# A change to a kernel

A Trainium2 kernel in raw Bass. Each change is traced through the code before it is run; then its result is given, and at the end why.

## The inputs

From the reference program:

~~~python
kernel_name = 'mk_macaron_d1_jaxref_r4_7565a8'
_drawn_inputs = setup_inputs
def setup_inputs(seed: int=0):
    np.random.seed(seed)
    _w = jnp.asarray
    def _L0_attn_setup():
        import jax, jax.numpy as jnp
        import numpy as np
        B, T, C, H = (2, 512, 256, 16)
        key = jax.random.key(seed)
        ks = jax.random.split(key, 6)
        x = jax.random.normal(ks[0], (B, T, C), dtype=jnp.float32)
        wq = jax.random.normal(ks[1], (C, H * 3), dtype=jnp.float32) * C ** (-0.5)
        wk = jax.random.normal(ks[2], (C, H * 3), dtype=jnp.float32) * C ** (-0.5)
        wv = jax.random.normal(ks[3], (C, C), dtype=jnp.float32) * C ** (-0.5)
        wo = jax.random.normal(ks[4], (C, C), dtype=jnp.float32) * C ** (-0.5)
        dirs = jax.random.normal(ks[5], (H, 3), dtype=jnp.float32)
        head_dirs = dirs / jnp.linalg.norm(dirs, axis=1, keepdims=True)
        scale = jnp.full((1,), 1.0 / np.sqrt(3.0), dtype=jnp.float32)
        return {'x': x, 'wq': wq, 'wk': wk, 'wv': wv, 'wo': wo, 'head_dirs': head_dirs, 'scale': scale}
    _L0_attn_in = _L0_attn_setup()
    def _L0_ffn_setup():
        import jax, jax.numpy as jnp
        import numpy as np
        DIM = 256
        HIDDEN = 768
        SCALE = 1.0 / 127.0
        def _dequant(w_int, dtype):
            return w_int.astype(dtype) * jnp.asarray(SCALE, dtype)
        key = jax.random.key(seed)
        k_x, k_g, k_u, k_d = jax.random.split(key, 4)
        x = jax.random.normal(k_x, (4, 512, DIM), dtype=jnp.float32)
        w_gate = jax.random.randint(k_g, (HIDDEN, DIM), -127, 128, dtype=jnp.int32)
        w_up = jax.random.randint(k_u, (HIDDEN, DIM), -127, 128, dtype=jnp.int32)
        w_down = jax.random.randint(k_d, (DIM, HIDDEN), -127, 128, dtype=jnp.int32)
        return {'x': x, 'w_gate': w_gate, 'w_up': w_up, 'w_down': w_down}
    _L0_ffn_in = _L0_ffn_setup()
    _d = {'L0_attn_x': _L0_attn_in['x'], 'L0_attn_wq': _L0_attn_in['wq'], 'L0_attn_wk': _L0_attn_in['wk'], 'L0_attn_wv': _L0_attn_in['wv'], 'L0_attn_wo': _L0_attn_in['wo'], 'L0_attn_head_dirs': _L0_attn_in['head_dirs'], 'L0_attn_scale': _L0_attn_in['scale'], 'L0_ffn_w_gate': _L0_ffn_in['w_gate'], 'L0_ffn_w_up': _L0_ffn_in['w_up'], 'L0_ffn_w_down': _L0_ffn_in['w_down']}
    _x0 = _d['L0_attn_x']
    _d['L0_attn_x'] = jax.random.normal(jax.random.fold_in(jax.random.key(seed), 1), (8, 1024, 256), dtype=_x0.dtype)
    del _x0
    return _d
def setup_inputs(seed=0):
    import zlib
    import numpy as np
    out = dict(_drawn_inputs(seed))
    spreads = {}
    factors = {'L0_attn_wq': 8.0,
     'L0_attn_wk': 8.0,
     'L0_attn_wv': 8.0,
     'L0_attn_wo': 8.0,
     'L0_attn_head_dirs': 8.0}
    for name, (base, spread) in spreads.items():
        noise = np.random.default_rng([zlib.crc32(name.encode()), seed]).standard_normal(out[name].shape)
        drawn = base * np.exp(spread * noise) if base else spread * noise
        out[name] = jnp.asarray(drawn.astype(out[name].dtype))
    for name, factor in factors.items():
        out[name] = (out[name] * factor).astype(out[name].dtype)
    return out
~~~

## The kernel

This version passes the check below. Parts that the changes do not touch are left out, as marked.

~~~python
import math
from contextlib import ExitStack
import concourse.bass as bass
from concourse import mybir
F32 = mybir.dt.float32
F32R = mybir.dt.float32r
BF16 = mybir.dt.bfloat16
I32 = mybir.dt.int32
ALU = mybir.AluOpType
ACT = mybir.ActivationFunctionType
AX_X = mybir.AxisListType.X
P = 128
CHUNK = 512
TPC = CHUNK // P
EPS = 1e-5
W_SCALE = 1.0 / 127.0
EXACT_MAX = 2048.0
MASKED = -1.0e30
SBUF_BASE = 16512
KEPT = 6528
LATE_INVERSE, LATE_PRODUCTS, LATE_OUTPUTS, LATE_ADDS = (0, 4), ((0, 2), (1, 0)), ((0, 4), (1, 1)), ((0, 5), (1, 2))
class Buffers:
    pass
class Layout:
    def __init__(self, nc, offset):
        self.nc, self.offset = nc, offset
    def skip(self, size):
        self.offset += size
        return self.offset - size
    def sb(self, name, shape, dt):
        size = math.prod(shape[1:]) * (2 if dt == BF16 else 4)
        at = self.skip((size + 31) // 32 * 32)
        return self.nc.alloc_sbuf_tensor_at(name, shape, dt, offset=at)
def ffn_buffers(nc, ctx, g, tag, lay, x_hi, x_lo, xn, w_lo, h_hi, h_lo):
    f = Buffers()
    f.tag = tag
# ... lines 37 to 43 left out
    def sem(name):
        return ctx.enter_context(nc.semaphore(f"{tag}_{name}"))
    f.int_loaded = [sem(f"int_loaded{n}") for n in range(3)]
# ... lines 47 to 50 left out
    f.xn_done, f.xt_done, f.xhi_done, f.xlo_done = (sem(n) for n in ("xn_done", "xt_done", "xhi_done", "xlo_done"))
# ... lines 52 to 56 left out
def ffn_stage(nc, ctx, g, f, w_gate, w_up, w_down, x_in, x_out, hooks):
    C = w_gate.shape[0]
    HID = w_gate.shape[1]
    KC = C // P
    MH = HID // P
    T = g.x.shape[1]
    NCH = T // TPC
    OUT_SCALE = 0.5 * W_SCALE * W_SCALE
# ... lines 65 to 67 left out
    NW = KC * HID
    w_hi, w_lo, w_f32 = g.w_hi, f.w_lo, g.w_f32
    w_ints = (w_f32 if first_ffn else f.w_loaded)[:, :].bitcast(I32)
    gate_up, xt_ps, y_ps = g.gate_up, g.xt_ps, g.y_ps
    x_hi, x_lo, xn, h_hi, h_lo, act_sb, h_sb = f.x_hi, f.x_lo, f.xn, f.h_hi, f.h_lo, f.act_sb, f.h_sb
    stats, mv, var_eps, rstd = f.stats, f.mv, f.var_eps, f.rstd
    int_loaded, hi_done, f32_done, lo_done = f.int_loaded, f.hi_done, f.f32_done, f.lo_done
    x_loaded, stats_done, mv_done, vareps_done, rstd_done = (
        f.x_loaded, f.stats_done, f.mv_done, f.vareps_done, f.rstd_done)
    xn_done, xt_done, xhi_done, xlo_done = f.xn_done, f.xt_done, f.xhi_done, f.xlo_done
    gate_done, up_done, act_done, h_done = f.gate_done, f.up_done, f.act_done, f.h_done
    hhi_done, hlo_done, y_done, x_done, x_stored = f.hhi_done, f.hlo_done, f.y_done, f.x_done, f.x_stored
    max_done, above_done, sum_done = f.max_done, f.above_done, f.sum_done
    parts = [slice(n * NW, (n + 1) * NW) for n in range(3)]
    def view(w, n):
        k = KC if n < 2 else MH
        return w[:, n * NW:(n + 1) * NW].rearrange("p (k n) -> p k n", k=k)
    def tiles(c):
        return x[:, c * TPC:(c + 1) * TPC, :]
    def half(c, n):
        return x[:, c * TPC + 2 * n:c * TPC + 2 * n + 2, :]
    def tile(c, i):
        return x[:, c * TPC + i, :]
    def wait(eng, semaphore, value):
        if value > 0:
            eng.wait_ge(semaphore, value)
    block = ctx.enter_context(nc.Block())
    @block.sync
    def _(sp):
        def load_weight(n):
            w = (w_gate, w_up, w_down)[n]
            sp.dma_start(w_ints[:, parts[n]].rearrange("p (k n) -> p k n", k=w.shape[0] // P),
                         w.rearrange("(k p) n -> p k n", p=P)).then_inc(int_loaded[n], 16)
        if first_ffn:
            for c in range(NCH):
                wait(sp, x_loaded[c % 2], c // 2 * 16)
                sp.dma_start(tiles(c), x_in[:, c * TPC:(c + 1) * TPC, :]).then_inc(x_loaded[c % 2], 16)
                if c == 0:
                    for n in range(3):
                        load_weight(n)
        else:
            for n in range(3):
                load_weight(n)
        hooks.sync(sp)
        if x_out is not None:
            for c in range(NCH):
                sp.wait_ge(x_done, (c + 1) * 2)
                sp.dma_start(x_out[:, c * TPC:(c + 1) * TPC, :], tiles(c)).then_inc(x_stored[c % 2], 16)
            for p in range(2):
                sp.wait_ge(x_stored[p], NCH // 2 * 16)
    @block.gpsimd
    def _(pool):
        hook = hooks.gpsimd(pool)
        def rstd_of(c):
            pool.wait_ge(mv_done, c + 1 - made)
            nc.gpsimd.tensor_tensor(var_eps[:, :], mv[:, :, 1], g.eps[:, 0:TPC], ALU.add).then_inc(vareps_done, 1)
            pool.wait_ge(vareps_done, c + 1 - made)
            nc.gpsimd.tensor_tensor(rstd[:, :], var_eps[:, :], g.neg_half[:, 0:TPC],
                                    ALU.pow).then_inc(rstd_done, 1)
        def step(c):
            if c + 1 < NCH:
                rstd_of(c + 1)
            for m in range(MH):
                n = c * MH + m
                pool.wait_ge(h_done, n + 1)
                pool.wait_ge(hhi_done, n + 1)
                wait(pool, y_done, (c - 1) * 2)
                nc.gpsimd.tensor_tensor(h_lo[c % 2][:, m, :], h_sb[:, m % 3, :], h_hi[c % 2][:, m, :],
                                        ALU.subtract).then_inc(hlo_done, 1)
                hook(c, m)
        if first_ffn:
            pool.wait_ge(g.consts_done, g.N_CONSTS)
            rstd_of(0)
        pool.wait_ge(g.flag_done, 1)
        has_low = pool.value_load(g.flag[0:1, 0:1], min_val=0, max_val=1 << 30)
        with pool.If(has_low > 0):
            for n in range(3):
                if first_ffn:
                    pool.wait_ge(hi_done, n + 1)
                    source = w_f32
                else:
                    pool.wait_ge(int_loaded[n], 16)
                    nc.gpsimd.tensor_copy(f.w_loaded[:, parts[n]], w_ints[:, parts[n]]).then_inc(f32_done, 1)
                    pool.wait_ge(f32_done, n + 1)
                    source = f.w_loaded
                nc.gpsimd.tensor_tensor(w_lo[:, parts[n]], source[:, parts[n]], w_hi[:, parts[n]],
                                        ALU.subtract).then_inc(lo_done, 1)
        for c in range(NCH):
            step(c)
        hook(NCH, 0)
    @block.scalar
    def _(act):
        hook = hooks.scalar(act)
        def split_x(c):
            for kc in range(KC):
                act.wait_ge(xt_done, (c - made) * KC + kc + 1)
                nc.scalar.copy(x_hi[c % 2][:, kc, :], xt_ps[:, kc, :]).then_inc(xhi_done, 1)
        def step(c):
            def h_high(m):
                n = c * MH + m
                act.wait_ge(h_done, n + 1)
                wait(act, y_done, (c - 1) * 2)
                nc.scalar.copy(h_hi[c % 2][:, m, :], h_sb[:, m % 3, :]).then_inc(hhi_done, 1)
            for m in range(MH):
                n = c * MH + m
                act.wait_ge(gate_done, n + 1)
                wait(act, h_done, n - 2)
                nc.scalar.activation(act_sb[:, m % 3, :], gate_up[:, m % 2, 0, :], ACT.Silu,
                                     scale=W_SCALE).then_inc(act_done, 1)
                if m >= 1:
                    h_high(m - 1)
                if m == 4 and c + 1 < NCH:
                    split_x(c + 1)
                hook(c, m)
            h_high(MH - 1)
        def f32_weight(n):
            act.wait_ge(int_loaded[n], 16)
            nc.scalar.copy(w_f32[:, parts[n]], w_ints[:, parts[n]]).then_inc(f32_done, 1)
        def high_weight(n):
            act.wait_ge(f32_done, n + 1)
            nc.scalar.copy(w_hi[:, parts[n]], w_f32[:, parts[n]]).then_inc(hi_done, 1)
        if first_ffn:
            f32_weight(0)
            high_weight(0)
            f32_weight(1)
            f32_weight(2)
            split_x(0)
            high_weight(1)
            high_weight(2)
        hook(-1, 0)
        for c in range(NCH):
            step(c)
    @block.vector
    def _(dve):
        hook = hooks.vector(dve)
        def ln_stats(c):
            if first_ffn:
                dve.wait_ge(x_loaded[c % 2], c // 2 * 16 + 16)
            for i in range(TPC):
                last = nc.vector.bn_stats(stats[:, i, :], tile(c, i))
            last.then_inc(stats_done, 1)
        def ln_gather():
            for i in range(TPC):
                last = nc.vector.bn_aggr(mv[:, i, :], stats[:, i, :])
            last.then_inc(mv_done, 1)
        def ln_norm(c):
            dve.wait_ge(rstd_done, c + 1 - made)
            wait(dve, xt_done, (c - made) * KC)
            for i in range(TPC):
                last = nc.vector.tensor_scalar(xn[:, i, :], tile(c, i), mv[:, i, 0:1], rstd[:, i:i + 1],
                                               ALU.subtract, ALU.mult)
            last.then_inc(xn_done, 1)
        def split_x(c):
            for kc in range(KC):
                dve.wait_ge(xhi_done, (c - made) * KC + kc + 1)
                nc.vector.tensor_tensor(x_lo[c % 2][:, kc, :], xt_ps[:, kc, :], x_hi[c % 2][:, kc, :],
                                        ALU.subtract).then_inc(xlo_done, 1)
        def residual(c, n):
            dve.wait_ge(y_done, c * 2 + n + 1)
            nc.vector.scalar_tensor_tensor(out=half(c, n), in0=y_ps[:, n, :, :], scalar=OUT_SCALE,
                                           in1=half(c, n), op0=ALU.mult, op1=ALU.add).then_inc(x_done, 1)
        def step(c):
            def up(m):
                n = c * MH + m
                dve.wait_ge(act_done, n + 1)
                dve.wait_ge(up_done, n + 1)
                wait(dve, hlo_done, n - 2)
                nc.vector.tensor_tensor(h_sb[:, m % 3, :], act_sb[:, m % 3, :], gate_up[:, m % 2, 1, :],
                                        ALU.mult).then_inc(h_done, 1)
            for m in range(MH):
                if m == 0 and c + 1 < NCH:
                    ln_stats(c + 1)
# ... lines 240 to 251 left out
        def largest_integer(n):
            dve.wait_ge(f32_done, n + 1)
            nc.vector.tensor_reduce(g.int_max[:, n:n + 1], w_f32[:, parts[n]], AX_X, ALU.max,
                                    apply_absolute_value=True).then_inc(max_done, 1)
# ... lines 256 to 272 left out
    def _(pe):
        hook = hooks.tensor(pe)
        def transpose_x(c):
            pe.wait_ge(xn_done, c + 1 - made)
            wait(pe, xlo_done, c * KC)
            hooks.free_xt(pe, c)
            for kc in range(KC):
                for i in range(TPC):
                    last = nc.tensor.transpose(xt_ps[:, kc, i * P:(i + 1) * P],
                                               xn[:, i, kc * P:(kc + 1) * P], g.ident[:, :])
                last.then_inc(xt_done, 1)
        def products(n, m, moving_hi, moving_lo, exact):
            for kc in range(KC):
                s = slice(m * P, (m + 1) * P)
                yield view(w_hi, n)[:, kc, s], moving_hi[:, kc, :]
                yield view(w_hi, n)[:, kc, s], moving_lo[:, kc, :]
                if not exact:
                    yield view(w_lo, n)[:, kc, s], moving_hi[:, kc, :]
                    yield view(w_lo, n)[:, kc, s], moving_lo[:, kc, :]
        def stage(exact):
            def down(c, i):
                if i == 0:
                    pe.wait_ge(hlo_done, (c + 1) * MH)
                    hooks.free_y(pe, c)
                if i % 2 == 0:
# ... lines 298 to 311 left out
            def step(c):
                pe.wait_ge(xlo_done, (c + 1) * KC)
                if c == 0 and not exact:
                    pe.wait_ge(lo_done, 3)
# ... lines 316 to 350 left out
HPG = 4
ROWS = 32
HD3 = 3
PARTS = 3
PROBS = 4
BANKS = 7
ROW_MAX = HD3 * PARTS * PARTS
ROW_ALL = ROW_MAX + PARTS
SIDE = {"MT": (230, "act", 477), "XT": (440, "act", 477), "QK": (860, "dve", 400), "V": (860, "act", 260),
        "WO": (860, "dve", 340)}
def columns(pieces):
    return sum(n for _, _, n, _ in pieces)
SEQ_PARTS = 4
class Clocks:
    SWITCH, READ, FREE = 97.0, 300.0, 110.0
    QUEUE = {"SAVE": (1900.0, 2000.0), "LK": (450.0, 2700.0), "LQ": (400.0, 2200.0), "NM": (2850.0, 1400.0),
             "OW": (500.0, 2200.0), "OR": (660.0, 2200.0), "SR": (500.0, 3000.0), "IW": (500.0, 1200.0),
             "IR": (700.0, 4000.0)}
    SMALL = (0.0, 598.25, 74.53, 368.65, -286.80)
    HUNGRY, WAITED, SINGLE, LAG, IN_MODE, TURN = 1.91, 1.84, 206.64, 3703.07, -261.99, 164.23
    def __init__(self):
        self.free = {"pe": 0.0, "act": 0.0, "dve": 0.0, "pool": 0.0, "sp": 0.0}
        self.bank = [0.0] * BANKS
        self.done = {}
        self.later = []
        self.mode = None
    def move(self, kind, ready):
        busy, landing = self.QUEUE[kind]
        self.free["sp"] = max(self.free["sp"], ready) + busy
        return self.free["sp"] + landing
    def read(self, engine, start, busy):
        self.free[engine] = max(self.free[engine], start) + busy
        return self.free[engine]
    def switch(self, mode):
        return self.SWITCH if self.mode not in (None, mode) else 0.0
    def multiply(self, mode, busy, after=0.0):
        start = max(self.free["pe"], after) + self.switch(mode)
        self.mode = mode
        self.free["pe"] = start + busy
        return self.free["pe"]
    def banks_at(self, k):
        return sorted(self.bank)[k - 1] + self.FREE if k else 0.0
    def take_bank(self):
        n = min(range(BANKS), key=lambda k: self.bank[k])
        self.bank[n] = 1e18
        return n
def attention_plan(NT, NG):
# ... lines 398 to 409 left out
    early = len([1 for u in exp_units if u[0] == 0])
    first_half = len([1 for u in max_units if u[0] == 0])
    NE, NM = len(exp_units), len(max_units)
    def group(n):
        return n // NG, n % NG
    def side_work(s):
        return {0: [("STAT", 1, 0), ("AGGR", 1, 0), ("NORM", 1, 0)] + [("WO", -1, n) for n in range(per)] +
                   [("XT", 1, 0, 0), ("XT", 1, 0, 1), ("QK", 1, 0), ("QK", 1, 1), ("STAT", 1, 1), ("AGGR", 1, 1)],
                1: [("V", 1, n) for n in range(per)] +
                   [("NORM", 1, 1), ("XT", 1, 1, 0), ("XT", 1, 1, 1), ("QK", 1, 2), ("QK", 1, 3)],
                2: [("WO", -1, n) for n in range(per, NT)] + [("V", 1, n) for n in range(per, NT)]}.get(s, [])
    def at_unit(s, u):
        return {(0, 4): [("VA", 0, NG - 1)], (3, 4): [("VA", 1, 0)], (3, 5): [("VA", 1, 1)],
                (3, 6): [("VA", 1, 2)]}.get((s, u), [])
    c = Clocks()
    done = c.done
    def seen(*key):
        return done.get(key, 0.0)
    def unit_of(e):
        return exp_units[e[3]] if e[0] == "S" else max_units[e[3]]
    def burst_times(members):
        masks, tiles = 0.0, [0.0] * HPG
        for e in members:
            _, pieces, masked = unit_of(e)
            masks += 55 * len(masked)
            tiles[e[4]] += sum(max(0.417 * n, 91.0) for _, _, n, _ in pieces) + 10
        return max(tiles), masks
# ... lines 437 to 455 left out
    def after(t, *e):
        c.later.append((t, e))
# ... lines 458 to 500 left out
    def stage(s):
# ... lines 502 to 519 left out
        def exps(e):
            return max(seen("S", e[2], e[3], j) for j in range(HPG)) + c.FREE
        def side_ready(e):
            before = {"XT": ("NORM", *e[2:3]), "WO": ("ON", e[2] // per, NG // 2 - 1),
                      "QK": ("XT", e[2] // 2, 1), "V": ("XT", e[2] // per, 1)}[e[0]]
            return seen(*before) + c.FREE
        def usable_scores(now):
            if not scores:
                return []
            u = scores[0][0]
            if values and u >= (values[0][3] + PROBS if values[0][2] == s else PROBS - 1):
                return []
            if u in (0, early) and seen("NM", s, int(u > 0)) > now + 50:
                return []
            return [x for x in scores[:HPG] if x[0] == u]
# ... lines 535 to 557 left out
        while scores or maxima or values or work or turns:
# ... lines 559 to 646 left out
            else:
# ... lines 648 to 651 left out
                spent += busy if choice == "side" else 0.0
                d = c.bank[n] = c.read(engine, t + c.READ + (300 if e[0] == "QK" else 0), reader)
                done[(e[0], *e[2:])] = d
                if e[0] == "QK":
                    done["P", e[2]] = c.read("pool", d + 150, 1200)
                    if e[2] == SEQ_PARTS - 1:
# ... lines 658 to 661 left out
                    out.append((("NM", *e[1:]), ()))
        return out
    done["MM", 0, 1], done["NM", 0, 1] = 1.0, 1e17
    for s in range(3 * NG):
        stage(s % NG)
    body = [e for s in range(NG) for e in stage(s)]
    turn = iter(range(1 << 30))
    def lines(events):
        return [(e, tuple(next(turn) % BANKS for _ in users(e))) for e in events]
    def users(e):
        return e[2] if e[0] == "B" else (e,) if e[0] in SIDE else ()
    def bursts(half):
        return [("B", 1, tuple(("max", 1, 0, u, j, u * HPG + j) for j in range(HPG)))
                for u in (range(first_half) if half == 0 else range(first_half, NM))]
    early_work = {(2, 0): [("FOLD", 1)],
                  (14, 1): [("STAT", 1, 0), ("AGGR", 1, 0)], (14, 4): [("NORM", 1, 0)],
                  (14, 5): [("STAT", 1, 1), ("AGGR", 1, 1)],
                  (15, 0): [("XT", 1, 0, 0), ("XT", 1, 0, 1)],
                  (15, 1): [("NORM", 1, 1), ("QK", 1, 0), ("QK", 1, 1), ("V", 1, 0), ("V", 1, 1)],
                  (15, 2): [("V", 1, 2), ("V", 1, 3), ("XT", 1, 1, 0), ("XT", 1, 1, 1)],
                  (15, 3): [("QK", 1, 2), ("QK", 1, 3)]}
    values = [("V", 1, n) for n in range(per, NT)]
    first, others = bursts(0), bursts(1)
    prologue = [("CLEAR", 1), ("LK", 1, 0), ("LQ", 1, 0, 0), ("LQ", 1, 0, 1), ("LQ", 1, 1, 0)]
    prologue += [("LK", 1, g) for g in range(1, NG - 1)]
    prologue += first[:2] + values[:2] + first[2:] + values[2:] + [("MM", 1, 0, 0), ("MT", 1, 0, 0), ("NM", 1, 0, 0)]
    prologue += [("VA", 1, g) for g in range(NG - 1)] + others + [("MM", 1, 0, 1)]
    epilogue = [(e[0], 0, *e[2:]) for e, _ in body if e[0] != "B" and e[1] < 0]
    last_value = [e for e in epilogue if e[0] == "PV"]
    ending = [(e, (), ()) for e in epilogue if e[0] not in ("PV", "WO")]
    def part(keep):
        out = []
        for e, banks in body:
            if e[0] == "B":
                kept = [(m, n) for m, n in zip(e[2], banks) if keep(m)]
                if kept:
                    out.append((("B", 0, tuple(m for m, _ in kept)), tuple(n for _, n in kept)))
            elif keep(e):
                out.append((e, banks))
        return out
    def final(e):
        return e[1] <= 0 or (e[0] in ("STAT", "AGGR", "NORM", "XT") and e[2] == 0)
    sections = [lines(prologue), part(lambda e: e[1] >= 0), body, part(final) + lines(last_value)]
    beginning, spare = [], {4: None, 5: None}
# ... lines 706 to 729 left out
def Attention(nc, ctx, g_, ffn1, ffn2, between, kept, large, wq, wk, wv, wo, head_dirs, scale, B):
    x = g_.x
    C = wv.shape[0]
    KC = C // P
    H = head_dirs.shape[0]
    HD = C // H
    NG = H // HPG
    T = x.shape[1]
    NT = T // B
    SEQ = NT * P
    NTC = SEQ // CHUNK
    QKW = H * HD3
    K0 = 64
    QT = 2 * P
    exp_units, early, max_units, first_half, sections, beginning, ending = attention_plan(NT, NG)
    NE, NC, NM = len(exp_units), len(exp_units) * HPG, len(max_units) * HPG
    NMH, first_max = len(max_units), first_half * HPG
    def sem(name):
        return ctx.enter_context(nc.semaphore(f"at_{name}"))
    def keep(name, shape, dt):
        return kept.sb(f"at_{name}", shape, dt)
    w_qk = keep("w_qk", [P, KC, P], F32)
# ... lines 752 to 793 left out
    with ExitStack() as psum:
        banks = psum.enter_context(nc.psum_tensor("at_banks", [P, BANKS, CHUNK], F32))
        o_ps = psum.enter_context(nc.psum_tensor("at_o_ps", [P, CHUNK], F32))
    q_dram = nc.dram_tensor("q_rows_dram", [B, H, ROWS, SEQ], BF16).ap()
    k_dram = nc.dram_tensor("k_rows_dram", [B, H, ROWS, SEQ], BF16).ap()
# ... lines 799 to 802 left out
    o_dram = nc.dram_tensor("o_rows_dram", [B, NTC, NG, HPG, ROWS, CHUNK], F32).ap()
    inv_dram = nc.dram_tensor("inv_sum_dram", [B, NTC, H, CHUNK], F32).ap()
    stats_done, mv_done, vareps_done, rstd_done, xn_done = (
        sem(n) for n in ("stats_done", "mv_done", "vareps_done", "rstd_done", "xn_done"))
    xt_ready, xt_copied = sem("xt_ready"), sem("xt_copied")
    qk_ready, qk_first, qk_rest_done, qk_second, qk_third = (
        sem(n) for n in ("qk_ready", "qk_first", "qk_rest_done", "qk_second", "qk_third"))
    v_ready, v_copied, v_placed = sem("v_ready"), sem("v_copied"), sem("v_placed")
# ... lines 811 to 826 left out
    wo_ready, x_done = sem("wo_ready"), sem("x_done")
    SAVES = PARTS * PARTS * 16
    LOADS = HPG * 16
    NQ, NX = SEQ // QT, 2 * KC
    GE, GC, GM = NG * NE, NG * NC, NG * NM
    def freed(e):
        kind, db = e[0], e[1]
        if kind == "S":
            return exp_done, GC, (db * NG + e[2]) * NC + e[5] + 1
        if kind == "max":
            return max_done, GM, (db * NG + e[2]) * NM + e[5] + 1
        if kind == "MT":
            return max_t_done, NG * NTC, (db * NG + e[2]) * NTC + e[3] + 1
        if kind == "XT":
            return xt_copied, NX, db * NX + e[2] * KC + e[3] + 1
        s, n = {"QK": (qk_rest_done, NQ), "V": (v_copied, NT), "WO": (x_done, NT)}[kind]
        return s, n, db * n + e[2] + 1
    KINDS = {"sync": ("SAVE", "LK", "LQ", "NM", "OW", "OR", "SR", "IW", "IR"),
# ... lines 845 to 848 left out
    def emit_all(events, kinds, emit, b, at):
        for e, used, held in events:
            if e[0] == "B":
                mine = [(m, u, h) for m, u, h in zip(e[2], used, held) if m[0] in kinds]
                if "B" in kinds:
                    emit(e, used, held, b, at)
                for m, u, h in mine:
                    emit(m, (u,), (h,), b, at)
            elif e[0] in kinds:
                emit(e, used, held, b, at)
    def run(kinds, emit):
        emit_all(sections[0], kinds, emit, -1, lambda per, c: c - per)
        emit_all(sections[1], kinds, emit, 0, lambda per, c: c)
        for b in range(1, B - 1):
            emit_all(sections[2], kinds, emit, b, lambda per, c, b=b: b * per + c)
        emit_all(sections[3], kinds, emit, B - 1, lambda per, c: (B - 1) * per + c)
    def begin(where, kinds, emit):
        emit_all([x for at_chunk, x in beginning if at_chunk == where], kinds, emit, -1, lambda per, c: c - per)
    def end(kinds, emit):
        emit_all(ending, kinds, emit, B - 1, lambda per, c: (B - 1) * per + c)
    pool_waits, dve_waits, sp_waits = sem("pool_waits"), sem("dve_waits"), sem("sp_waits")
    def wait(eng, semaphore, value, passed=None):
        if not (isinstance(value, int) and value <= 0):
            w = eng.wait_ge(semaphore, value)
            if passed is not None:
                w.then_inc(passed, 1)
    def xn_of(b):
        return ffn1.xn if b < 0 else xn
    def repeated(mask, n):
        return mask[:, :].rearrange("p (o n) -> p o n", o=1).broadcast_to([P, n, P])
    def calls(db, g, u, j=0):
        return (db * NG + g) * NC + u * HPG + j
    def sync_emit(sp):
        def emit(e, used, held, b, at):
            kind, db = e[0], e[1]
            if kind == "SAVE":
                wait(sp, qk_first, at(NQ, (db + 1) * NQ), sp_waits)
                wait(sp, qk_third, at(NQ, (db + 1) * NQ), sp_waits)
                of_k, n = divmod(e[2], PARTS)
                for m in range(PARTS):
# ... lines 889 to 898 left out
            elif kind == "LQ":
                _, _, g, c = e
                s = slice(c * CHUNK, (c + 1) * CHUNK)
                wait(sp, q_saved, at(SAVES, (db + 1) * SAVES), sp_waits)
                wait(sp, pv_done, at(GE, (db * NG + g - 2) * NE + (early if c == 0 else NE)), sp_waits)
                rows = q_dram[bass.ds(b + db, 1), g * HPG:(g + 1) * HPG, :, s].rearrange("o h r t -> (o h r) t")
                sp.dma_start(q_rows[:, g % 2, s], rows).then_inc(q_loaded[g % 2][c], 16)
# ... lines 906 to 921 left out
            elif kind in ("OR", "IR"):
                _, _, c, k = e
                s = slice(c * CHUNK, (c + 1) * CHUNK)
                if kind == "OR":
                    wait(sp, o_written[c][k], at(KC * 16, (db + 1) * KC * 16), sp_waits)
                    wait(sp, wo_ready, at(NT, (db - 1) * NT + (c + 1) * TPC), sp_waits)
                    rows = o_dram[b + db, c, k * KC:(k + 1) * KC, :, 0:HD, :].rearrange("g j d t -> (g j) d t")
                    sp.dma_start(o_c[:, k, s], rows).then_inc(oc_loaded[c][k], 16)
# ... lines 930 to 942 left out
    def gpsimd_emit(pool):
        def emit(e, used, held, b, at):
# ... lines 945 to 958 left out
            elif kind == "QK":
                n = db * NQ + e[2]
                s = slice(e[2] * QT, (e[2] + 1) * QT)
                wait(pool, qk_rest_done, at(NQ, n + 1), pool_waits)
                wait(pool, q_saved, at(SAVES, db * SAVES))
                wait(pool, k_saved, at(SAVES, db * SAVES), pool_waits)
                nc.gpsimd.tensor_copy(qk_parts[:, 1, s], qk_rest[:, e[2] % 2, :]).then_inc(qk_second, 1)
                wait(pool, qk_second, at(NQ, n + 1))
                nc.gpsimd.tensor_tensor(qk_parts[:, 2, s], qk_rest[:, e[2] % 2, :], qk_parts[:, 1, s],
                                        ALU.subtract).then_inc(qk_third, 1)
            elif kind == "MM":
# ... lines 970 to 980 left out
                wait(pool, mt_ready, at(NG * NTC, n), pool_waits)
                nc.gpsimd.tensor_copy(parts[0], m).then_inc(max_first, 1)
                wait(pool, max_first, at(NG * NTC, n + 1))
                nc.gpsimd.tensor_tensor(rest, m, parts[0], ALU.subtract).then_inc(max_rest_done, 1)
                wait(pool, max_rest_done, at(NG * NTC, n + 1), pool_waits)
                nc.gpsimd.tensor_copy(parts[1], rest).then_inc(max_second, 1)
                wait(pool, max_second, at(NG * NTC, n + 1))
                nc.gpsimd.tensor_tensor(parts[2], rest, parts[1], ALU.subtract).then_inc(max_parts_done, 1)
            elif kind == "ON":
                _, _, c, k = e
# ... lines 991 to 994 left out
            elif kind == "VA":
                g = e[2]
                wait(pool, v_copied, at(NT, (db + 1) * NT))
                wait(pool, pv_done, at(GE, ((db - 1) * NG + g + 1) * NE), pool_waits)
                hs = slice(g * HPG, (g + 1) * HPG)
# ... lines 1000 to 1004 left out
    def scalar_emit(act):
        def emit(e, used, held, b, at):
# ... lines 1007 to 1015 left out
            elif kind == "O":
                _, _, g, tc = e
                wait(act, pv_done, at(GE, (db * NG + g) * NE + (early if tc == 0 else NE)))
                wait(act, o_written[tc][g // KC], at(KC * 16, db * KC * 16))
                nc.scalar.copy(o_t[:, g, tc * CHUNK:(tc + 1) * CHUNK], o_ps[:, :]).then_inc(o_done, 1)
            elif kind == "XT":
                _, _, h, kc = e
                wait(act, xt_ready, at(NX, db * NX + h * KC + kc + 1))
                wait(act, v_ready, at(NT, db * NT + h * TPC))
                wait(act, qk_ready, at(NQ, db * NQ + h * NQ // 2))
                if b < 0:
                    act.wait_ge(rows_set, 2 * 16)
                if b + db == B:
                    act.wait_ge(q_saved, B * SAVES)
                    act.wait_ge(k_saved, B * SAVES)
                    nc.scalar.copy(ffn2.x_hi[0][:, kc, :], banks[:, used[0], :]).then_inc(xt_copied, 1)
                else:
                    nc.scalar.copy(xn_t[:, kc, :], banks[:, used[0], :]).then_inc(xt_copied, 1)
            elif kind == "QK":
                t = e[2]
                wait(act, qk_ready, at(NQ, db * NQ + t + 1))
                wait(act, q_saved, at(SAVES, db * SAVES))
                wait(act, k_saved, at(SAVES, db * SAVES))
# ... lines 1039 to 1045 left out
            else:
                i = e[2]
                wait(act, v_ready, at(NT, db * NT + i + 1))
                wait(act, v_placed, at(NG, db * NG))
                nc.scalar.copy(v_sb[:, i, :], banks[:, used[0], 0:C]).then_inc(v_copied, 1)
        return emit
    def vector_emit(dve):
        def token_tile(b, db, i):
            return x[:, bass.ds((b + db) % B * NT + i, 1), :].rearrange("p a c -> p (a c)")
        def emit(e, used, held, b, at):
            kind, db = e[0], e[1]
            if kind == "FOLD":
# ... lines 1058 to 1072 left out
                nc.vector.tensor_copy(ident_bf[:], g_.ident[:]).then_inc(fold, 1)
            elif kind == "STAT":
                h = e[2]
                for i in range(TPC):
                    last = nc.vector.bn_stats(stats[:, i, :], token_tile(b, db, h * TPC + i))
                last.then_inc(stats_done, 1)
            elif kind == "AGGR":
                n = db * 2 + e[2]
                wait(dve, xn_done, at(2, n))
                wait(dve, stats_done, at(2, n + 1), dve_waits)
                for i in range(TPC):
                    last = nc.vector.bn_aggr(mv[:, i, :], stats[:, i, :])
                last.then_inc(mv_done, 1)
            elif kind == "NORM":
                h = e[2]
                n = db * 2 + h
                wait(dve, rstd_done, at(2, n + 1))
                wait(dve, xt_ready, at(NX, n * KC))
                if b < 0:
                    dve.wait_ge(ffn1.xt_done, x.shape[1] // TPC * KC)
                for i in range(TPC):
                    last = nc.vector.tensor_scalar(xn_of(b)[:, i, :], token_tile(b, db, h * TPC + i), mv[:, i, 0:1],
                                                   rstd[:, i:i + 1], ALU.subtract, ALU.mult)
                last.then_inc(xn_done, 1)
            elif kind == "XT":
                if b + db == B:
                    kc = e[3]
                    wait(dve, xt_copied, at(NX, db * NX + kc + 1))
                    nc.vector.tensor_tensor(ffn2.x_lo[0][:, kc, :], banks[:, used[0], :], ffn2.x_hi[0][:, kc, :],
                                            ALU.subtract).then_inc(ffn2.xlo_done, 1)
            elif kind == "QK":
                n = db * NQ + e[2]
                wait(dve, qk_first, at(NQ, n + 1))
                wait(dve, qk_third, at(NQ, db * NQ + e[2] - 1))
                s = slice(e[2] * QT, (e[2] + 1) * QT)
                nc.vector.tensor_tensor(qk_rest[:, e[2] % 2, :], banks[:, used[0], 0:QT], qk_parts[:, 0, s],
                                        ALU.subtract).then_inc(qk_rest_done, 1)
            elif kind == "max":
                _, _, g, m, j, turn = e
# ... lines 1112 to 1132 left out
            else:
                i = e[2]
                wait(dve, wo_ready, at(NT, db * NT + i + 1))
                nc.vector.tensor_tensor(token_tile(b, db, i), banks[:, used[0], 0:C], token_tile(b, db, i),
                                        ALU.add).then_inc(x_done, 1)
        return emit
    def tensor_emit(pe):
# ... lines 1140 to 1153 left out
        def emit(e, used, held, b, at):
            kind, db = e[0], e[1]
            free = {}
            for h in held:
                if h is not None and h[0] == "XT" and b + h[1] == B:
                    pe.wait_ge(ffn2.xlo_done, h[3] + 1)
                elif h is not None:
                    semaphore, per, count = freed(h)
# ... lines 1162 to 1194 left out
            elif kind == "PV":
                _, _, g, u = e
                tc, pieces, _ = exp_units[u]
                if u == 0:
                    wait(pe, v_placed, at(NG, db * NG + g + 1))
                if u in (0, early):
                    wait(pe, o_done, at(NG * 2, (db * NG + g) * 2 + tc))
                wait(pe, exp_done, at(GC, calls(db, g, u + 1)))
                for k, off, n, o in pieces:
                    for j in range(HPG):
                        last = nc.tensor.matmul(o_ps[ROWS * j:ROWS * (j + 1), off:off + n],
                                                v_aug[:, k, g * HPG + j, :],
                                                probs[:, (g * NE + u) % PROBS, j, o:o + n],
                                                start=(u in (0, early)), stop=(u in (early - 1, NE - 1)))
                last.then_inc(pv_done, 1)
            elif kind == "MT":
                _, _, g, c = e
                wait(pe, max_parts_done, at(NG * NTC, (db * NG + g) * NTC + c + 1))
                for i in range(TPC):
                    last = nc.tensor.matmul(banks[:, used[0], i * P:(i + 1) * P], max_parts[:, i, :],
                                            ident_bf[:, :], start=True, stop=True)
                last.then_inc(mt_ready, 1)
            elif kind == "XT":
                _, _, h, kc = e
                wait(pe, xn_done, at(2, db * 2 + h + 1))
                if b < 0 and h == 0:
                    pe.wait_ge(ffn1.xlo_done, x.shape[1] // TPC * KC)
                for i in range(TPC):
                    last = nc.tensor.transpose(banks[:, used[0], i * P:(i + 1) * P],
                                               xn_of(b)[:, i, kc * P:(kc + 1) * P], g_.ident[:, :])
                last.then_inc(xt_ready, 1)
            elif kind == "QK":
                h, t = e[2] // 2, e[2] % 2 * QT
                wait(pe, xt_copied, at(NX, db * NX + (h + 1) * KC))
                for kc in range(KC):
                    last = nc.tensor.matmul(banks[:, used[0], 0:QT], w_qk[:, kc, :], xn_t[:, kc, t:t + QT],
                                            start=(kc == 0), stop=(kc == KC - 1))
                last.then_inc(qk_ready, 1)
            elif kind == "V":
                h, t = e[2] // TPC, e[2] % TPC * P
                wait(pe, xt_copied, at(NX, db * NX + (h + 1) * KC))
                for kc in range(KC):
# ... lines 1237 to 1239 left out
            else:
# ... lines 1241 to 1244 left out
                for kc in range(KC):
                    last = nc.tensor.matmul(banks[:, used[0], 0:C], o_c[:, kc, i * P:(i + 1) * P], w_o[:, kc, :],
                                            start=(kc == 0), stop=(kc == KC - 1))
                last.then_inc(wo_ready, 1)
        return emit
    self = Buffers()
    self.early, self.late = Buffers(), Buffers()
# ... lines 1252 to 1268 left out
    def early_gpsimd(pool):
        emit = gpsimd_emit(pool)
        def hook(c, m):
            if (c, m) == (1, 0):
                pool.wait_ge(ffn1.hi_done, 3)
                pool.wait_ge(g_.flag_done, 1)
                nc.gpsimd.memset(minus_one[:], -1.0).then_inc(ones_set, 1)
# ... lines 1276 to 1279 left out
                                        base=0, pattern=[[-1, P]], channel_multiplier=1).then_inc(masks_done, 1)
                nc.gpsimd.affine_select(out=past[:], in_=past[:], compare_op=ALU.is_ge, fill=MASKED,
                                        base=0, pattern=[[1, P]], channel_multiplier=-1).then_inc(masks_done, 1)
            begin((c, m), KINDS["gpsimd"], emit)
        return hook
    def early_scalar(act):
        emit = scalar_emit(act)
        return lambda c, m: begin((c, m), KINDS["scalar"], emit)
    def early_vector(dve):
        emit = vector_emit(dve)
        nc.vector.memset(w_qk[:], 0.0).then_inc(qk_cleared, 1)
        return lambda c, m: begin((c, m), KINDS["vector"], emit)
    def early_tensor(pe):
        emit = tensor_emit(pe)
        return lambda c, m: begin((c, m), KINDS["tensor"], emit)
    def nothing(pe, c):
        pass
    self.early.sync, self.early.gpsimd, self.early.scalar = early_sync, early_gpsimd, early_scalar
    self.early.vector, self.early.tensor = early_vector, early_tensor
    self.early.free_xt, self.early.free_y = nothing, nothing
    def main(stage):
        block = stage.enter_context(nc.Block())
        @block.sync
        def _(sp):
            sp.dma_start(w_o[:, :, :], wo.rearrange("(k p) n -> p k n", p=P)).then_inc(o_loaded, 16)
            run(KINDS["sync"], sync_emit(sp))
        @block.gpsimd
        def _(pool):
            run(KINDS["gpsimd"], gpsimd_emit(pool))
        @block.scalar
        def _(act):
            run(KINDS["scalar"], scalar_emit(act))
        @block.vector
        def _(dve):
            run(KINDS["vector"] + ("WO",), vector_emit(dve))
        @block.tensor
        def _(pe):
            run(KINDS["tensor"] + ("WO",), tensor_emit(pe))
    self.main = main
    def late_sync(sp):
        end(KINDS["sync"], sync_emit(sp))
    def late_gpsimd(pool):
        emit = gpsimd_emit(pool)
        def hook(c, m):
            if (c, m) in LATE_PRODUCTS:
                k = LATE_PRODUCTS.index((c, m))
                for e, used, held in [x for x in ending if x[0][0] == "ON" and x[0][2] == k]:
                    emit(e, used, held, B - 1, lambda per, n: (B - 1) * per + n)
        return hook
    def late_scalar(act):
        emit = scalar_emit(act)
        def hook(c, m):
            if c < 0:
                end(("O",), emit)
            if (c, m) == (1, 0):
                for k in range(KC):
                    act.wait_ge(o_written[NTC - 1][k], B * KC * 16)
        return hook
    def out_of(i):
        ps = g_.y_ps if i < TPC else g_.xt_ps[:, :, :].rearrange("p a (b n) -> p a b n", n=C)
        return ps[:, i % TPC // 2, i % 2, :]
    def late_vector(dve):
        emit = vector_emit(dve)
        def hook(c, m):
            if (c, m) == LATE_INVERSE:
                end(("RC",), emit)
            if (c, m) in LATE_ADDS:
                k = LATE_ADDS.index((c, m))
                for i in range(k * TPC, (k + 1) * TPC):
                    dve.wait_ge(wo_ready, (B - 1) * NT + i + 1)
                    row = x[:, (B - 1) * NT + i, :]
                    nc.vector.tensor_tensor(row, out_of(i), row, ALU.add).then_inc(x_done, 1)
        return hook
    def late_tensor(pe):
        def hook(c, m):
            if (c, m) in LATE_OUTPUTS:
                k = LATE_OUTPUTS.index((c, m))
                pe.wait_ge(on_done, ((B - 1) * NTC + k + 1) * KC)
                if k == 0:
                    pe.wait_ge(o_done, B * NG * 2)
                else:
                    pe.wait_ge(ffn2.xlo_done, 2 * KC)
                for i in range(k * TPC, (k + 1) * TPC):
                    for kc in range(KC):
                        last = nc.tensor.matmul(out_of(i), o_c[:, kc, i * P:(i + 1) * P], w_o[:, kc, :],
                                                start=(kc == 0), stop=(kc == KC - 1))
                    last.then_inc(wo_ready, 1)
        return hook
    def late_free_xt(pe, c):
        if c == 2:
            pe.wait_ge(x_done, B * NT)
    def late_free_y(pe, c):
        if c == 0:
            pe.wait_ge(x_done, (B - 1) * NT + TPC)
    self.late.sync, self.late.gpsimd, self.late.scalar = late_sync, late_gpsimd, late_scalar
    self.late.vector, self.late.tensor = late_vector, late_tensor
    self.late.free_xt, self.late.free_y = late_free_xt, late_free_y
    return self
def macaron(nc, x_in, wq, wk, wv, wo, head_dirs, scale, w_gate, w_up, w_down, out):
    B, SEQ, C = x_in.shape
    T = B * SEQ // P
    KC, MH = C // P, w_gate.shape[1] // P
    W = 3 * KC * MH * P
    x_tiles = x_in.rearrange("b (i p) c -> p (b i) c", p=P)
    out_tiles = out.rearrange("b (i p) c -> p (b i) c", p=P)
    with ExitStack() as ctx:
        lay = Layout(nc, SBUF_BASE)
        g = Buffers()
        g.x = lay.sb("x", [P, T, C], F32)
        g.ident = lay.sb("ident", [P, P], F32)
        g.ones = lay.sb("ones", [P, 1], F32)
        g.neg_half = lay.sb("neg_half", [P, 8], F32)
# ... lines 1392 to 1396 left out
        g.flag_done = ctx.enter_context(nc.semaphore("flag_done"))
        g.consts_done = ctx.enter_context(nc.semaphore("consts_done"))
        g.N_CONSTS = 5
        with ExitStack() as psum:
            g.gate_up = psum.enter_context(nc.psum_tensor("gate_up", [P, 2, 2, CHUNK], F32))
            g.xt_ps = psum.enter_context(nc.psum_tensor("xt_ps", [P, KC, CHUNK], F32))
            g.y_ps = psum.enter_context(nc.psum_tensor("y_ps", [P, TPC // 2, 2, C], F32))
# ... lines 1404 to 1413 left out
        ffn1 = ffn_buffers(nc, ctx, g, "ffn1", one, x_hi, x_lo, xn, w_lo, h_hi, h_lo)
        early = Layout(nc, between.offset)
# ... lines 1416 to 1424 left out
        ffn2 = ffn_buffers(nc, ctx, g, "ffn2", two, [x_0[0], x_1[0]], [x_0[1], x_1[1]], xn, w_lo,
                           [h_0[0], h_1[0]], [h_0[1], h_1[1]])
        ffn2.w_loaded = w_loaded
# ... lines 1428 to 1431 left out
            def _(pool):
                nc.gpsimd.memset(g.ones[:], 1.0).then_inc(g.consts_done, 1)
                nc.gpsimd.memset(g.neg_half[:], -0.5).then_inc(g.consts_done, 1)
                nc.gpsimd.memset(g.ident[:], 0.0).then_inc(g.consts_done, 1)
                nc.gpsimd.memset(g.eps[:], EPS).then_inc(g.consts_done, 1)
                pool.wait_ge(g.consts_done, 4)
                nc.gpsimd.affine_select(out=g.ident[:], in_=g.ident[:], compare_op=ALU.not_equal, fill=1.0,
                                        base=0, pattern=[[-1, P]], channel_multiplier=1).then_inc(g.consts_done, 1)
# ... lines 1440 to 1445 left out
def kernel(L0_attn_x, L0_attn_wq, L0_attn_wk, L0_attn_wv, L0_attn_wo, L0_attn_head_dirs, L0_attn_scale,
# ... lines 1447 to 1458 left out
    aps = [nc.dram_tensor(name, a.shape, mybir.dt.from_np(a.dtype), kind="ExternalInput").ap()
           for name, a in arrays.items()]
    out = nc.dram_tensor("out", arrays["x_in"].shape, F32, kind="ExternalOutput").ap()
# ... lines 1462 to 1465 left out
~~~

## The check

Each version is built for the chip and then run in the instruction-level simulator with its race detector on. The run must end, and the outputs must be finite and agree with the reference within bounds. A version can fail by a data race, a semaphore race, a deadlock, NaN or inf, wrong values, a read of memory that it has not written, or a refusal by the build. The simulator fills memory that was never written with NaN and refuses most reads of bytes that still belong to an earlier tile. The race detector takes semaphore waits and drains, with what follows from them, as order. Queue order serves between TensorE's matmuls and transposes, except in the row-tile case below; on another engine it does not order a compute instruction's write after an earlier compute instruction's read, whatever the distance. It also counts as data races, when nothing orders them, two engines on one PSUM bank and 32-partition quadrant, reads included; two matmuls from different row tiles of one tiling mode into one bank and quadrant; and two Pool instructions in which different Q7 cores both read or both write the same 16 partitions, the cores being counted from each operand's start partition. A wait on an engine's compute instruction covers its earlier compute instructions. Most reads of SBUF or PSUM bytes last written under another tensor's name are refused, padding included.

## Change 1, to the kernel above

~~~diff
--- before.py
+++ after.py
@@ -17,8 +17,8 @@
 EXACT_MAX = 2048.0
 MASKED = -1.0e30
 SBUF_BASE = 16512
-KEPT = 6528
-LATE_INVERSE, LATE_PRODUCTS, LATE_OUTPUTS, LATE_ADDS = (0, 4), ((0, 2), (1, 0)), ((0, 4), (1, 1)), ((0, 5), (1, 2))
+KEPT = 4352
+LATE_INVERSE, LATE_PRODUCTS, LATE_OUTPUTS, LATE_ADDS = (0, 3), ((0, 1), (0, 5)), ((0, 5), (1, 5)), ((0, 5), (1, 5))
 class Buffers:
     pass
 class Layout:
@@ -91,13 +91,15 @@
     def wait(eng, semaphore, value):
         if value > 0:
             eng.wait_ge(semaphore, value)
+    def ints(n):
+        return w_ints[:, parts[n]].rearrange("p (k n) -> p k n", k=KC if n < 2 else MH)
+    def weights(n):
+        return (w_gate, w_up, w_down)[n].rearrange("(k p) n -> p k n", p=P)
     block = ctx.enter_context(nc.Block())
     @block.sync
     def _(sp):
         def load_weight(n):
-            w = (w_gate, w_up, w_down)[n]
-            sp.dma_start(w_ints[:, parts[n]].rearrange("p (k n) -> p k n", k=w.shape[0] // P),
-                         w.rearrange("(k p) n -> p k n", p=P)).then_inc(int_loaded[n], 16)
+            sp.dma_start(ints(n), weights(n)).then_inc(int_loaded[n], 16)
         if first_ffn:
             for c in range(NCH):
                 wait(sp, x_loaded[c % 2], c // 2 * 16)
@@ -105,9 +107,6 @@
                 if c == 0:
                     for n in range(3):
                         load_weight(n)
-        else:
-            for n in range(3):
-                load_weight(n)
         hooks.sync(sp)
         if x_out is not None:
             for c in range(NCH):
@@ -146,6 +145,7 @@
                     pool.wait_ge(hi_done, n + 1)
                     source = w_f32
                 else:
+                    pool.dma_start(ints(n), weights(n)).then_inc(int_loaded[n], 16)
                     pool.wait_ge(int_loaded[n], 16)
                     nc.gpsimd.tensor_copy(f.w_loaded[:, parts[n]], w_ints[:, parts[n]]).then_inc(f32_done, 1)
                     pool.wait_ge(f32_done, n + 1)
@@ -213,6 +213,7 @@
         def ln_norm(c):
             dve.wait_ge(rstd_done, c + 1 - made)
             wait(dve, xt_done, (c - made) * KC)
+            hooks.free_xn(dve, c)
             for i in range(TPC):
                 last = nc.vector.tensor_scalar(xn[:, i, :], tile(c, i), mv[:, i, 0:1], rstd[:, i:i + 1],
                                                ALU.subtract, ALU.mult)
@@ -674,12 +675,13 @@
         return [("B", 1, tuple(("max", 1, 0, u, j, u * HPG + j) for j in range(HPG)))
                 for u in (range(first_half) if half == 0 else range(first_half, NM))]
     early_work = {(2, 0): [("FOLD", 1)],
-                  (14, 1): [("STAT", 1, 0), ("AGGR", 1, 0)], (14, 4): [("NORM", 1, 0)],
-                  (14, 5): [("STAT", 1, 1), ("AGGR", 1, 1)],
-                  (15, 0): [("XT", 1, 0, 0), ("XT", 1, 0, 1)],
-                  (15, 1): [("NORM", 1, 1), ("QK", 1, 0), ("QK", 1, 1), ("V", 1, 0), ("V", 1, 1)],
-                  (15, 2): [("V", 1, 2), ("V", 1, 3), ("XT", 1, 1, 0), ("XT", 1, 1, 1)],
-                  (15, 3): [("QK", 1, 2), ("QK", 1, 3)]}
+                  (13, 1): [("STAT", 1, 0), ("AGGR", 1, 0)], (13, 5): [("NORM", 1, 0)],
+                  (14, 0): [("XT", 1, 0, 0), ("XT", 1, 0, 1)],
+                  (14, 1): [("QK", 1, 0), ("QK", 1, 1), ("V", 1, 0), ("V", 1, 1)],
+                  (14, 2): [("V", 1, 2), ("V", 1, 3)],
+                  (14, 3): [("STAT", 1, 1), ("AGGR", 1, 1)], (14, 5): [("NORM", 1, 1)],
+                  (15, 0): [("XT", 1, 1, 0), ("XT", 1, 1, 1)],
+                  (15, 1): [("QK", 1, 2), ("QK", 1, 3)]}
     values = [("V", 1, n) for n in range(per, NT)]
     first, others = bursts(0), bursts(1)
     prologue = [("CLEAR", 1), ("LK", 1, 0), ("LQ", 1, 0, 0), ("LQ", 1, 0, 1), ("LQ", 1, 1, 0)]
@@ -1089,7 +1091,7 @@
                 wait(dve, rstd_done, at(2, n + 1))
                 wait(dve, xt_ready, at(NX, n * KC))
                 if b < 0:
-                    dve.wait_ge(ffn1.xt_done, x.shape[1] // TPC * KC)
+                    dve.wait_ge(ffn1.xt_done, (x.shape[1] // TPC - 1 + h) * KC)
                 for i in range(TPC):
                     last = nc.vector.tensor_scalar(xn_of(b)[:, i, :], token_tile(b, db, h * TPC + i), mv[:, i, 0:1],
                                                    rstd[:, i:i + 1], ALU.subtract, ALU.mult)
@@ -1217,8 +1219,8 @@
             elif kind == "XT":
                 _, _, h, kc = e
                 wait(pe, xn_done, at(2, db * 2 + h + 1))
-                if b < 0 and h == 0:
-                    pe.wait_ge(ffn1.xlo_done, x.shape[1] // TPC * KC)
+                if b < 0:
+                    pe.wait_ge(ffn1.xlo_done, (x.shape[1] // TPC - 1 + h) * KC)
                 for i in range(TPC):
                     last = nc.tensor.transpose(banks[:, used[0], i * P:(i + 1) * P],
                                                xn_of(b)[:, i, kc * P:(kc + 1) * P], g_.ident[:, :])
@@ -1292,11 +1294,18 @@
     def early_tensor(pe):
         emit = tensor_emit(pe)
         return lambda c, m: begin((c, m), KINDS["tensor"], emit)
-    def nothing(pe, c):
+    def nothing(eng, c):
         pass
+    def early_free_xt(pe, c):
+        if c == x.shape[1] // TPC - 1:
+            pe.wait_ge(v_copied, TPC)
+            pe.wait_ge(qk_rest_done, NQ // 2)
+    def early_free_xn(dve, c):
+        if c == x.shape[1] // TPC - 1:
+            dve.wait_ge(xt_ready, KC)
     self.early.sync, self.early.gpsimd, self.early.scalar = early_sync, early_gpsimd, early_scalar
     self.early.vector, self.early.tensor = early_vector, early_tensor
-    self.early.free_xt, self.early.free_y = nothing, nothing
+    self.early.free_xt, self.early.free_xn, self.early.free_y = early_free_xt, early_free_xn, nothing
     def main(stage):
         block = stage.enter_context(nc.Block())
         @block.sync
@@ -1358,7 +1367,7 @@
                 if k == 0:
                     pe.wait_ge(o_done, B * NG * 2)
                 else:
-                    pe.wait_ge(ffn2.xlo_done, 2 * KC)
+                    pe.wait_ge(ffn2.xlo_done, 3 * KC)
                 for i in range(k * TPC, (k + 1) * TPC):
                     for kc in range(KC):
                         last = nc.tensor.matmul(out_of(i), o_c[:, kc, i * P:(i + 1) * P], w_o[:, kc, :],
@@ -1366,14 +1375,14 @@
                     last.then_inc(wo_ready, 1)
         return hook
     def late_free_xt(pe, c):
-        if c == 2:
+        if c == 3:
             pe.wait_ge(x_done, B * NT)
     def late_free_y(pe, c):
         if c == 0:
             pe.wait_ge(x_done, (B - 1) * NT + TPC)
     self.late.sync, self.late.gpsimd, self.late.scalar = late_sync, late_gpsimd, late_scalar
     self.late.vector, self.late.tensor = late_vector, late_tensor
-    self.late.free_xt, self.late.free_y = late_free_xt, late_free_y
+    self.late.free_xt, self.late.free_xn, self.late.free_y = late_free_xt, nothing, late_free_y
     return self
 def macaron(nc, x_in, wq, wk, wv, wo, head_dirs, scale, w_gate, w_up, w_down, out):
     B, SEQ, C = x_in.shape
~~~

### Trace

1. The hunks.
- Constants: `KEPT` 6528 to 4352; `LATE_INVERSE` (0,3), `LATE_PRODUCTS` (0,1),(0,5), `LATE_OUTPUTS` and `LATE_ADDS` both (0,5),(1,5). Touches the `kept` layout, `y_ps`, `xt_ps`, `on_done`, `wo_ready`, `x_done`.
- `ints`, `weights`: helpers for the weight DMA views.
- Sync: ffn2's three weight loads removed.
- Pool: ffn2's load issued inside `If(has_low > 0)`; `int_loaded[n]`.
- `ln_norm`: new `hooks.free_xn(dve, c)`; `xn`.
- `early_work`: half 0 moves to (13,1) through (14,2), half 1 to (14,3) through (15,1); `ffn1.xn`, borrowed banks.
- NORM: wait `ffn1.xt_done >= (15 + h) * 2`.
- XT on PE: wait `ffn1.xlo_done >= (15 + h) * 2`, now for both halves.
- `early_free_xt`, `early_free_xn`: at c = 15, waits on `v_copied`, `qk_rest_done`, `xt_ready`.
- `late_tensor` k = 1: `ffn2.xlo_done >= 6`; `late_free_xt` at c = 3; late `free_xn` is `nothing`.

2. Sizes: T = 64, NCH = 16, KC = 2, MH = 6, NT = 8, NQ = 4, NTC = 2, NG = 4, B = 8. In ffn1, `split_x(0)` waits `(c - made) * KC + kc + 1`, so `made` is 0 there. In ffn2, chunk 0 is split by attention's `b + db == B` branch, so `made` is 1.

3. Weight DMA. `ints(2)` has k = MH = 6 and `w_down.shape[0] // P` gave the same split that `view` uses. Both sides are int32, and a direct DMA from Pool is allowed. Who else waits on ffn2's `int_loaded`? The printed waiters are `f32_weight` (first ffn only) and the Pool `If` itself. The integers lie in ±127, below `EXACT_MAX`, so the branch is probably skipped, and no printed line then reads `w_loaded`. The removed sync block carried no waits.

4. `KEPT` falls by 2176 bytes with no printed `keep` removed. Does the region still hold its tensors? `w_qk` takes 2·128·4 = 1024 bytes. The other `keep` calls and the use of `KEPT` in `macaron` are left out, so the sum cannot be formed and this stays unsettled.

5. The FFN `step` bodies of DVE and PE are left out, so the places of `ln_norm`, `transpose_x`, `down` and `residual` are bounded only by printed waits. ACT runs `split_x(c + 1)` at m = 4 of chunk c, waiting on `xt_done`. So `transpose_x(c + 1)` on PE and `ln_norm(c + 1)` on DVE fall in chunk c, early enough for m = 4. The old NORM at (14,4), waiting for `xt_done >= 32`, agrees.

6. Early `xn`, half 0. NORM at (13,5) waits `xt_done >= 30`. That is `transpose_x(14)` complete (15 chunks × 2), issued in chunk 13, so the read of `xn` precedes the overwrite. `ln_norm(15)` then waits `xt_ready >= 2`, the increment on the last transpose of XT(0,1) at PE (14,0), which covers both kc. Could that wait hang? XT(0) needs the attention `xn_done >= 1` (DVE (13,5), earlier in DVE order) and `xlo_done >= 30` (DVE `split_x(14)`). That split needs ACT's m = 4 of chunk 13 and must precede `ln_norm(15)`, which belongs to chunk 14. No cycle appears.

7. Early banks. XT(0) after `xlo_done >= 30` means chunk 14's readers of `xt_ps` are done. `transpose_x(15)` waits `v_copied >= 4` and `qk_rest_done >= 2`. V(0..1) are copied by ACT at (14,1) and V(2..3) at (14,2), after PE issues them at the same hooks. If `transpose_x(15)` stood before PE's (14,2) hook, PE would wait on its own later work. Its place is left out. The bound from step 5 allows m = 3, after the hook. `qk_rest_done` 2 follows `qk_first`, so ACT's QK reads are covered. `xt_copied >= 2` was waited by QK on PE. The reuse of `xt_ps` is ordered by these two waits.

8. Early half 1. NORM at (14,5) waits `xt_ready >= 2` and `xt_done >= 32`; the latter is reached before ACT's (14,4). XT(1) at (15,0) waits `xlo_done >= 32`. The ACT copy to `xn_t` waits `v_ready >= 4` and `qk_ready >= 2`, covering the half-0 readers. STAT(1) at (14,3) rewrites `stats` after AGGR(0), and NORM(0) waited `rstd_done` 1, which follows `mv_done`. AGGR(1) waits `xn_done >= 1`. STAT reads tiles 0–7, finished by residuals of chunks 0 and 1 long before. These waits close the step.

9. Late k = 0. Pool's ON products for half 0 come at (0,1). PE at (0,5) waits `on_done >= 30` and `o_done >= 64`, then writes `y_ps`. DVE at (0,5) waits `wo_ready >= 57..60`. `out_of(i)` is `ps[:, i % TPC // 2, i % 2, :]`, each 256 fp32, so i = 0,1 share one 2 KiB bank and i = 2,3 the next.

10. Trace that pair. PE issues the two matmuls for i = 0, incrementing `wo_ready` to 57, then at once the two for i = 1 into the same bank. DVE waits only `wo_ready >= 57` and reads `out_of(0)`. What orders PE's i = 1 write against that read? The Trainium skill, "PSUM — Partial Sum Buffer", states that a different address in the same bank and quadrant still collides. The order must therefore come from an earlier DVE wait.

11. In the passing version the outputs sat at (0,4) and the adds at (0,5). Before its (0,5) hook DVE ran `up(5)`, waiting `up_done >= 6`. PE increments that after its (0,4) hook, so all four output groups were covered. Now both sit at (0,5). If PE's hook follows the products of m = 5, `up_done >= 6` precedes the output matmuls. If both hooks come before the work of m, DVE has seen only `up_done >= 5`, again earlier than PE's hook. The hook positions are left out, but the printed ACT and Pool loops call `hook(c, m)` last in the body. With that form no wait covers i = 1: `act_done` and `hlo_done` derive from `gate_done` 6 and `h_done` at most, both earlier. DVE's read of i = 0 and PE's write of i = 1 on one bank are unordered.

12. Late k = 1 at (1,5) repeats this on `xt_ps`: i = 4,5 share a bank and DVE waits `wo_ready >= 61` alone. `xlo_done >= 6` (chunks 0, 1, 2) frees the bank beforehand, and `late_free_xt` at c = 3 waits `x_done >= 64`, which is consistent.

13. A hang first? Pool's ON for half 1 moves to (0,5), after RC at DVE (0,3), and its waits are left out. ACT's waits on `o_written` at (1,0) depend on the sync queue. `late_free_y` at c = 0 waits `x_done >= 60`, reached by the adds at (0,5), provided `down(0, 0)` follows PE's (0,5) hook. It waits `hlo_done >= 6`, so it comes after m = 5. No printed cycle exists.

14. Weighing. The early reordering closes on printed waits. `KEPT` and the place of `transpose_x(15)` remain unseen risks that would strike earlier. The same-bank pair of steps 10–11 lacks an ordering wait on every schedule, since between two engines the detector counts only waits and drains, with what follows from them. The forecast is a PSUM bank conflict on `y_ps` at ffn2's (0,5) hook.

Verdict before the run: it fails with a data race (chance of passing: 12 in 100).

### Result

The version failed with a data race.

~~~text
PsumBankConflict: PSUM bank conflict (core 0): DVE READ(y_ps) and the earlier PE WRITE(y_ps) both use PSUM bank 6, partitions 0-31, and nothing orders them: the earlier instruction is PE instruction #8565 and engine DVE is only synchronized with PE instructions through #8563.
Prior Instruction I-28755 :  PE Matmult out=[dt.float32@y_ps_set+256:[[1024, 128], [1, 256]]] in=[dt.float32@at_w_o_119_set+256:[[512, 128], [1, 256]], dt.float32@at_o_c_118_set+1152:[[2048, 128], [1, 128]]] start_tensor_calc=False stop_tensor_calc=True tile_size=(128, 128) tile_position=(0, 0)  update:S[at_wo_ready]++1
Current Instruction I-27954 : DVE TensorTensor wait:S[at_wo_ready]>=57 out=[dt.float32@x_49_set+14336:[[16384, 128], [1, 256]]] in=[dt.float32@y_ps_set:[[1024, 128], [1, 256]], dt.float32@x_49_set+14336:[[16384, 128], [1, 256]]] op=AluOpType.add  update:S[at_x_done]++1
~~~

## Trying a fix

Steps 10 and 11 found it: `wo_ready>=57` orders DVE through #8563, while #8565 is the i = 1 write at `y_ps_set+256`, still in bank 6. The wait must count both groups of a bank; step 12's `xt_ps` pairs take the same cure.

~~~diff
--- before.py
+++ after.py
@@ -1356,5 +1356,5 @@
                 k = LATE_ADDS.index((c, m))
                 for i in range(k * TPC, (k + 1) * TPC):
-                    dve.wait_ge(wo_ready, (B - 1) * NT + i + 1)
+                    dve.wait_ge(wo_ready, (B - 1) * NT + i // 2 * 2 + 2)
                     row = x[:, (B - 1) * NT + i, :]
                     nc.vector.tensor_tensor(row, out_of(i), row, ALU.add).then_inc(x_done, 1)
~~~

The waits become 58, 58, 60, 60 and 62, 62, 64, 64, so each bank's last matmul precedes its first add. PE issues a half's four groups in one hook without waiting on that half's adds, so no cycle arises there. Left-out places remain the risk: DVE's split for chunk 2 must precede its (1,5) hook, and the smaller `KEPT` must still protect what the later output matmuls read. A pass is likelier than not. Chance of passing: 77 in 100.

The patched version passed the check.

The run confirms that the patched version ends with agreeing outputs and that the risks named in the forecast did not strike under this check; it was not run on a chip. The patch cures the fault and keeps the change whole. It gives up only the forbidden overlap: the next bank's matmuls may still run beside an add. The forecast said openly which risks rested on left-out lines.

## Why change 1 failed

The rule comes from the Trainium skill, "PSUM — Partial Sum Buffer": two engines that access one bank and quadrant at the same time collide even at disjoint columns. Before the change, the outputs at (0,4) were likely covered, ahead of the adds at (0,5), by DVE's `up_done` wait in `up(5)`; the hook positions are left out. On a chip an overlap raises `PSUM_COLLISION` and can give the reader wrong data (not run).

The trace in hindsight. The verdict and the forecast of the trace were right. Steps 9 to 11 decided it, with the bank pairing and the wait value that the message shows. Steps 5, 7, 11 and 13 rested on places in the left-out FFN `step` bodies of DVE and PE, and step 4 on left-out `keep` calls; step 11's conclusion that no wait covers i = 1 is borne out by the message. The patched version differs from the failing one in one wait, and its pass settles for the simulator the doubts on `KEPT`, the place of `transpose_x(15)` and a late hang. Step 12's repeat on `xt_ps` was not reached by the failing run; the patched wait covers it too.

To carry over. When a change moves PSUM-writing matmuls or their reader in a schedule, check that every matmul into the reader's bank and quadrant, not just those into its columns, is ordered against the read: either the reader's engine waits for the matmul, by this wait or an earlier one, or the matmul waits for the read. Another wait that used to cover them may now come too early to do so.
